# Gated cross-attention with layer norm, followed by a gated feed-forward block

A Trainium2 kernel in raw Bass, and a series of changes to it. Each change is traced through the code, then its result is given.

The kernel handles eight batch blocks, and each engine runs its own fixed list of stages, such as `PE_ORDER` and `ACT_ORDER`, once per block. Jobs and start lists, with some stages of round 0, prepare the keys, values and weights. In each later round but the last, the attention of one block overlaps the feed-forward of the block before it and the preparation of the next. Most matmul operands are split into a high and a low part, written by ScalarE and by VectorE or GpSimd, and the products are summed in PSUM banks that the stages share. SP issues the loads, the stores and the in-place copies of the feed-forward weights. Counting semaphores alone order the engines and the DMAs, and separate end lists finish the last block tile by tile.

## The inputs

The reference program's inputs, by name, type and shape:

~~~text
x: float32 [8, 256, 256]
ctx_1024: float32 [8, 77, 256]
L0_xattn_ln_gamma: float32 [256]
L0_xattn_ln_beta: float32 [256]
L0_xattn_w_q: float32 [256, 1024]
L0_xattn_w_kv: float32 [256, 2048]
L0_xattn_w_out: float32 [1024, 256]
L0_xattn_b_out: float32 [256]
L0_xattn_gate: float32 [1]
L0_ffn_w_gate: int32 [768, 256]
L0_ffn_w_up: int32 [768, 256]
L0_ffn_w_down: int32 [256, 768]
~~~

## The kernel

This version passes the check below. Parts that the changes do not touch are left out, as marked.

~~~python
from contextlib import ExitStack
import concourse.bass as bass
from concourse import mybir
F32 = mybir.dt.float32
F32R = mybir.dt.float32r
I32 = mybir.dt.int32
ACT = mybir.ActivationFunctionType
ALU = mybir.AluOpType
AXIS_X = mybir.AxisListType.X
P = 128
BANK = 512
HEADS = 16
EPS = 1e-5
RSQRT_SEED = 0x5F3759DF
HOISTED = 2
MISC_BANKS = (6, 7, 3)
SCORE_BANKS = (0, 1, 2)
LAST_BANKS = (1, 2, 4, 5, 0, 7)
LAST_X1T_BANKS = (0, 6)
LAST_DOWN_BANKS = (3, 6)
PE_ORDER = "T0 S2 T1 X1T S3 V0 XT G0 G1 G2 T2 G3 S0 T3 G4 G5 V1 S1 O0 O1 D0 D1".split()
DVE_ORDER = "LN1 M2 LN Z2 X1 M3 O0 H0 Z3 H1 H2 M0 H3 H4 O1 Z0 H5 M1 R0 Z1 R1 AG Y0 Y1".split()
ACT_ORDER = "Ta C0 C1 E2 X1 O0 X WO t0 t1 E3 t2 h0 C2 Tb t3 h1 C3 h2 t4 E0 h3 O1 h4 t5 h5 E1".split()
POOL_ORDER = "P2 Ta X h0 P3 B WO h1 h2 h3 h4 Tb P0 h5 P1 XS2".split()
SP_ORDER = "RES V LN WD OUT".split()
PE_END = "O0.7 O1.7 xa D0.7 ga0 ga1 ga2 ga3 ga4 ga5 xb D1.7 gb0 gb1 gb2 gb3 gb4 gb5 da db".split()
ACT_END = "xa ta0 ta1 ha0 ta2 ha1 ta3 ha2 ta4 ha3 ta5 xb ha4 tb0 ha5 tb1 hb0 tb2 hb1 tb3 hb2 tb4 hb3 tb5 hb4 hb5".split()
DVE_END = ("R0.7 na0 na1 na2 na3 na4 na5 na6 na7 na8 na9 na10 na11 la R1.7 xa nb0 nb1 nb2 Y0.7 nb3 nb4 Ha0 nb5 nb6 Ha1 nb7 nb8 Ha2 "
           "nb9 nb10 nb11 lb Ha3 Ha4 xb Ha5 Hb0 Y1.7 Hb1 Hb2 Hb3 Hb4 Hb5 ya yb").split()
POOL_END = "ha0 ha1 ha2 ha3 ha4 ha5 hb0 hb1 hb2 hb3 hb4 hb5".split()
PE_START = "v0 XT v1 v2 v3 S0 v4 FL S1 v5 v6 v7 v8 v9".split()
ACT_START = "Ta X v0 v1 v2 v3 Tb v4 E0 v5 TG E1 v6 v7 v8 v9".split()
DVE_START = "LN B0 B1 B2 BC M0 BR s4 M1 Z0 Z1 s5 s6 s7 BI".split()
POOL_START = "XS F0 F1 F2 Ta X Tb P0 P1".split()
ACT_TS = "1 3 5 6 8 10 12 13 15".split()
STATS_AFTER = "k2 w0 w1 k3 k4 w2 t2 t3".split()
V_BANKS = (4, 5, None, 2, 3, 4, 5, 4, 3, None)
FIRST_X = 4
CTX_FIRST = 3
WARM_UP = (8, 2)
EXACT = 4096.0
QUANT = 1.0 / 127.0
def xattn_ffn_kernel(nc, x, ctx_in, ln_gamma, ln_beta, w_q, w_kv, w_out, b_out, gate,
                     w_gate, w_up, w_down, out):
    B, S, D = x.shape
    K = ctx_in.shape[1]
    INNER = w_q.shape[1]
    DH = INNER // HEADS
    HID = w_gate.shape[0]
    DC = D // P
    NT = S // P
    IC = INNER // P
    FC = HID // P
    HK = HEADS * K
    HG = HEADS // 2
    HB = HG // 2
    CR = B * K
    RC = (CR + P - 1) // P
    HALF = B // 2
    HC = HALF * K
    SCALE = DH ** -0.5
    NU = 2 * NT
    GK = HG * K
    BK = HB * K
    Q = NT * P
    WP = 4
    WK_AT = (0, 1, 2, 4, 6, IC)
    VS = 4
    LN_STEPS = 2 + 9
    X_STEPS = 4 + 12
# ... lines 71 to 74 left out
    v_scratch = nc.dram_tensor("v_scratch", (CR, INNER), F32, kind="Internal").ap()
    whole, weights_in, parts_in, before_loop = ExitStack(), ExitStack(), ExitStack(), ExitStack()
    with whole:
        def sem(name):
            return whole.enter_context(nc.semaphore(name))
        def sb(name, shape, dt=F32, where=whole):
            return where.enter_context(nc.sbuf_tensor(name, shape, dt))
# ... lines 82 to 164 left out
        ps = whole.enter_context(nc.psum_tensor("ps", [P, 8, BANK], F32))
# ... lines 166 to 220 left out
        def wait(eng, s, value):
            if isinstance(value, int) and value <= 0:
                return
            eng.wait_ge(s, value)
# ... lines 225 to 253 left out
        def job_of(token):
            if token[0] == "v":
                return first_v + int(token[1:])
# ... lines 257 to 268 left out
        def evacuated(eng, n):
            if n in by_act:
                eng.wait_ge(s_act, by_act[n])
            if n in by_dve:
                eng.wait_ge(s_dve, by_dve[n])
        def residual_of(b, ago=0):
            return stream[:, (b + ago) % 2]
        def x_room(b):
            return x_ln[:] if b == 0 else x_rooms[:, (b - 1) % 4 * NT:((b - 1) % 4 + 1) * NT, :]
        def score_bank(b, u, r):
            return SCORE_BANKS[(2 * NU * b + 2 * u + r) % len(SCORE_BANKS)]
        def last(b):
            return isinstance(b, int) and b == B
        def hid_of(b, f):
            return t_all[:, 0, f, 0:Q] if last(b) else hid[:, f % 2, :]
        def tanh_of(b, f):
            return t_all[:, 1, f, 0:Q] if last(b) else tanh_g[:, f % 2, :]
        def gate_up_psum(b, f):
            return ps[:, LAST_BANKS[f], :] if last(b) else ps[:, bank[f"G{f}"], :]
        def tile(t):
            return slice(t * P, (t + 1) * P)
        def count_in_tile(t, f):
            return FC * (B - 1) + FC * t + f + 1
        def down_psum(b, t):
            return ps[:, LAST_DOWN_BANKS[t] if last(b) else bank[f"D{t}"], 0:D]
        def x1t_psum(t):
            return ps[:, LAST_X1T_BANKS[t], 0:DC * P].rearrange("p (c q) -> p c q", c=DC)
        def rows(r):
            return min(P, CR - r * P)
# ... lines 298 to 308 left out
        def v_slot(r):
            return r if r < VS else VS - 2
# ... lines 311 to 342 left out
        def start(order, stages):
            for name in order:
                part, fn, *args = stages.get(name, (None, None))
                if part == "start":
                    fn(*args)
                elif part == "next":
                    fn(0, *args)
                else:
                    stages["job"](job_of(name))
        def finish(order, stages):
            for token in order:
                name, _, b = token.partition(".")
                part, fn, *args = stages[name]
                if b:
                    fn(int(b), *args)
                else:
                    fn(*args)
# ... lines 360 to 374 left out
        def first_round(order, stages):
            body(order, stages, 0, ffn=False)
        def other_rounds(order, stages, later=()):
            for b in range(1, B - 1):
                body(order, stages, b)
            body(order, stages, B - 1, nxt=False, later=later)
        block = whole.enter_context(nc.Block())
        @block.sync
        def _(sp):
            def weights_in_place(i):
                if i == 1:
                    sp.wait_ge(s_wol, 1)
                if i == 2:
                    sp.wait_ge(s_ln, 2 * X_STEPS)
                for f in range(FC // 2):
                    evacuated(sp, first_f + i * FC // 2 + f)
                sp.dma_start((wg, wu, wd)[i][:].bitcast(F32), (wg_t, wu_t, wd_t)[i][:]).then_inc(s_wf[i], 16)
            def load_res(b):
                if isinstance(b, int) and b == 0:
                    sp.wait_ge(s_job, last_v + 1)
                if isinstance(b, int) and b == 1:
                    sp.wait_ge(s_wf[0], 16)
                if not (isinstance(b, int) and b < 2):
                    sp.wait_ge(y_out, 16 * (b - 1))
                sp.dma_start(residual_of(b), x_dram[:, b]).then_inc(xres_in, 16)
            def load_ln(n):
                if n < B:
                    sp.wait_ge(xhat_done, NT * n)
                    sp.dma_start(x_ln[:], x_dram[:, n]).then_inc(xln_in, 16)
            def store(b):
                if last(b):
                    for t in range(NT):
                        sp.wait_ge(y_done, NT * (b - 1) + t + 1)
                        sp.dma_start(out_dram[:, b - 1, t], residual_of(b, 1)[:, t]).then_inc(y_out, 16)
                    return
                sp.wait_ge(y_done, NT * b)
                sp.dma_start(out_dram[:, b - 1], residual_of(b, 1)).then_inc(y_out, 16)
            def load_v(n):
                if isinstance(n, int) and n == 1:
                    weights_in_place(0)
                    weights_in_place(1)
                    for s in s_vrow:
                        sp.wait_ge(s, 16)
                wait(sp, pv_done, NU * n)
                sp.dma_start(v[:], v_scratch.rearrange("(b k) n -> b k n", k=K)[n]).then_inc(v_in, 16)
            w_kv_rows = w_kv.rearrange("(c p) n -> p c n", p=P)
            whole_rows = ctx_rows[0:(RC - 1) * P, :].rearrange("(r p) d -> p r d", p=P)
            sp.dma_start(ctx_raw[:, 0:CTX_FIRST, :], whole_rows[:, 0:CTX_FIRST, :]).then_inc(s_ctx[0], 16)
            for i in range(WP):
                cols = slice(i * INNER // WP, (i + 1) * INNER // WP)
                sp.dma_start(wk_raw[:, :, cols], w_kv_rows[:, :, cols]).then_inc(s_wk[i], 16)
                if i == 0:
                    sp.dma_start(ctx_raw[:, CTX_FIRST:RC - 1, :], whole_rows[:, CTX_FIRST:RC - 1, :]).then_inc(s_ctx[1], 16)
                    sp.dma_start(ctx_raw[0:rows(RC - 1), RC - 1, :], ctx_rows[(RC - 1) * P:CR, :]).then_inc(s_ctx[1], 16)
            sp.dma_start(wq_raw[:], w_q.rearrange("(c p) n -> p c n", p=P)).then_inc(s_in["wq"], 16)
            def load_room(b):
                sp.dma_start(x_room(b), x_dram[:, b]).then_inc(s_xs[(b - 1) % 4], 16)
# ... lines 432 to 438 left out
            sp.dma_start(gamma[:], ln_gamma.rearrange("(c p) -> p c", p=P),
                          allow_slow_non_contiguous=True).then_inc(s_in["small"], 16)
            sp.dma_start(beta[:], ln_beta.rearrange("(c p) -> p c", p=P),
                          allow_slow_non_contiguous=True).then_inc(s_in["small"], 16)
            sp.dma_start(tgate[:], gate.rearrange("(a n) -> a n", a=1).to_broadcast([P, 1])).then_inc(s_in["small"], 16)
            sp.dma_start(bias[:], b_out.rearrange("(a n) -> a n", a=1).to_broadcast([P, D])).then_inc(s_in["small"], 16)
# ... lines 445 to 449 left out
            load_ln(1)
            for r in range(RC):
                for n in range(2):
                    evacuated(sp, first_v + 2 * r + n)
                sp.dma_start(v_scratch[r * P:r * P + rows(r), :],
                             v_out[0:rows(r), v_slot(r), :]).then_inc(s_vrow[r], 16)
                if r == 1:
                    sp.wait_ge(s_vrow[0], 16)
                    load_v(0)
            stages = {"RES": ("now", load_res), "LN": ("next", lambda n: load_ln(n + 1)), "WD": ("first", weights_in_place, 2),
                      "OUT": ("ffn", store), "V": ("next", load_v)}
            first_round(SP_ORDER, stages)
            other_rounds(SP_ORDER, stages)
            body(SP_ORDER, stages, B, now=False, nxt=False)
            sp.wait_ge(y_out, 16 * (B - 1 + NT))
        @block.tensor
        def _(pe):
            mm = nc.tensor.matmul
            def job(n):
# ... lines 469 to 482 left out
                if kind == "k":
                    i = j[1]
                    if i in WK_AT:
                        pe.wait_ge(s_wkl, WK_AT.index(i) + 1)
                    ws = slice(i * P, (i + 1) * P)
                    for n2 in range(2):
# ... lines 489 to 541 left out
                ins.then_inc(s_job, 1)
            def warm_up(at, times):
                for _ in range(times):
                    mm(ps[:, at, 0:P], ident[:], ident[:], start=True, stop=True)
            def transpose_largest():
                pe.wait_ge(s_row, 1)
                pe.wait_ge(xn_done, DC)
                nc.tensor.transpose(ps[0:1, bank["XT"], 0:P], largest_row[:], ident[:]).then_inc(s_rows, 1)
# ... lines 550 to 555 left out
            def claim(b, name):
                if isinstance(b, int) and b < 0:
                    return
                user = last_user(b, name)
                if user:
                    pe.wait_ge(*user)
            def scores(b, u):
                g, t = divmod(u, NT)
                if u == 0:
                    pe.wait_ge(xnhi_done, b + 1)
                if t == 0:
                    pe.wait_ge(thi_done, 2 * b + g + 1)
                if isinstance(b, int) and b == 0 and u == 1:
                    evacuated(pe, first_v + V_BANKS.index(SCORE_BANKS[2]))
                qs = slice(t * P, (t + 1) * P)
                for r in range(2):
                    o = ps[:, score_bank(b, u, r), 0:BK]
                    wait(pe, sub_done, 2 * NU * b + 2 * u + r + 1 - len(SCORE_BANKS))
                    cols = slice((g * HG + r * HB) * K, (g * HG + (r + 1) * HB) * K)
                    for c in range(DC):
                        mm(o, xn_hi[:, c, qs], t_hi[:, c, cols], start=c == 0, stop=False)
                    if t == 0 and r == 0:
                        pe.wait_ge(tlo_done, 2 * b + g + 1)
                    for c in range(DC):
                        mm(o, xn_hi[:, c, qs], t_lo[:, c, cols], start=False, stop=False)
                    if u == 0 and r == 0:
                        pe.wait_ge(xnlo_done, b + 1)
                    for c in range(DC):
                        ins = mm(o, xn_lo[:, c, qs], t_hi[:, c, cols], start=False, stop=c == DC - 1)
                    ins.then_inc(scores_done, 1)
            def transpose_probs(b, g, t):
                u = NT * g + t
                pe.wait_ge(probs_done, NU * b + u + 1)
                if isinstance(b, int) and b == 0 and u == 0:
                    for at in (4, 5):
                        evacuated(pe, last_v - V_BANKS[::-1].index(at))
                for q in range(2):
                    m = 2 * t + q
                    if m < 2:
                        wait(pe, olo_done, NU * b + 2 * g + m - 1)
                    else:
                        pe.wait_ge(pt_copied, 8 * b + 4 * g + m - 1)
                    for h in range(HB):
                        hh = q * HB + h
                        ins = nc.tensor.transpose(ps_p[0:K, m % 2, h * P:(h + 1) * P],
# ... lines 601 to 614 left out
            def transpose_x(n):
                pe.wait_ge(xhat_done, NT * (n + 1))
                if isinstance(n, int) and n == 0:
                    evacuated(pe, last_t)
                if isinstance(n, int) and n == 1:
                    pe.wait_ge(s_flag, 1)
                claim(n - 1, "XT")
                for c in range(DC):
                    for t in range(NT):
                        ins = nc.tensor.transpose(ps[:, bank["XT"], c * Q + t * P:c * Q + (t + 1) * P],
                                                  x_hat[:, t, c * P:(c + 1) * P], ident[:])
                ins.then_inc(xt_done, 1)
            def transpose_x1(b):
                pe.wait_ge(x1hat_done, NT * b)
                for c in range(DC):
                    for t in range(NT):
                        ins = nc.tensor.transpose(ps[:, bank["X1T"], c * Q + t * P:c * Q + (t + 1) * P],
                                                  x1_hat[:, t, c * P:(c + 1) * P], ident[:])
                ins.then_inc(x2t_done, 1)
            def transpose_x1_tile(t):
                pe.wait_ge(x1hat_done, NT * (B - 1) + t + 1)
                if t == 1:
                    pe.wait_ge(x1_done, NT * B)
                for c in range(DC):
                    ins = nc.tensor.transpose(x1t_psum(t)[:, c, :], x1_hat[:, t, c * P:(c + 1) * P], ident[:])
                ins.then_inc(x2t_done, 1)
            def whole(ap, general):
                return ap.bitcast(F32) if general else ap
            def gate_up(b, f, general):
                if f == 0:
                    pe.wait_ge(s_wf[0], 16)
                    pe.wait_ge(s_wf[1], 16)
                    pe.wait_ge(x2hi_done, b)
                claim(b, f"G{f}")
                fs = slice(f * P, (f + 1) * P)
                o = gate_up_psum(b, f)
                for w, at in ((wg, 0), (wu, Q)):
                    for x2 in (x2_hi, x2_lo):
                        if f == 0 and at == 0 and x2 is x2_lo:
                            pe.wait_ge(x2lo_done, b)
                        for c in range(DC):
                            ins = mm(o[:, at:at + Q], whole(w[:, c, fs], general), whole(x2[:, c, :], general),
                                     start=x2 is x2_hi and c == 0, stop=x2 is x2_lo and c == DC - 1)
                ins.then_inc(gu_done, 1)
            def gate_up_tile(t, f, general):
                if f == 0:
                    pe.wait_ge(x2hi_done, B + t)
                if t == 1:
                    pe.wait_ge(hid_done, count_in_tile(0, f))
                elif LAST_BANKS[f] == bank["D0"]:
                    pe.wait_ge(y_done, NT * (B - 2) + 1)
                fs = slice(f * P, (f + 1) * P)
                o = gate_up_psum(B, f)
                for w, at in ((wg, t * P), (wu, Q + t * P)):
                    for x2 in (x2_hi, x2_lo):
                        if f == 0 and w is wg and x2 is x2_lo:
                            pe.wait_ge(x2lo_done, B + t)
                        for c in range(DC):
                            ins = mm(o[:, at:at + P], whole(w[:, c, fs], general), whole(x2[:, c, tile(t)], general),
                                     start=x2 is x2_hi and c == 0, stop=x2 is x2_lo and c == DC - 1)
                ins.then_inc(gu_done, 1)
            def down_tile(t, general):
                if t == 0:
                    pe.wait_ge(y_done, NT * (B - 1))
                o = ps[:, LAST_DOWN_BANKS[t], 0:D]
                for f in range(FC):
                    pe.wait_ge(hhi_done, count_in_tile(t, f))
                    mm(o, whole(h_hi[:, f, tile(t)], general), whole(wd[:, f, :], general), start=f == 0, stop=False)
                    pe.wait_ge(hlo_done, count_in_tile(t, f))
                    ins = mm(o, whole(h_lo[:, f, tile(t)], general), whole(wd[:, f, :], general), start=False, stop=f == FC - 1)
                ins.then_inc(down_done, 1)
            def down(b, t, general):
                if t == 0:
                    pe.wait_ge(s_wf[2], 16)
                claim(b, f"D{t}")
                o = ps[:, bank[f"D{t}"], 0:D]
                ts = slice(t * P, (t + 1) * P)
                for f in range(FC):
                    if t == 0:
                        pe.wait_ge(hhi_done, FC * (b - 1) + f + 1)
                    mm(o, whole(h_hi[:, f, ts], general), whole(wd[:, f, :], general), start=f == 0, stop=False)
                    if t == 0:
                        pe.wait_ge(hlo_done, FC * (b - 1) + f + 1)
                    ins = mm(o, whole(h_lo[:, f, ts], general), whole(wd[:, f, :], general), start=False, stop=f == FC - 1)
                ins.then_inc(down_done, 1)
            def project(b, t):
# ... lines 701 to 713 left out
                ins.then_inc(proj_done, 1)
            def stages_of(general):
                stages = {"X1T": ("ffn", transpose_x1), "XT": ("next", transpose_x)}
                for u in range(NU):
                    stages[f"S{u}"] = ("next" if u < HOISTED else "now", scores, u)
                    stages[f"T{u}"] = ("now", transpose_probs, u // NT, u % NT)
                for t in range(NT):
                    stages[f"V{t}"] = ("now", values, t)
                    stages[f"D{t}"] = ("ffn", down, t, general)
                    stages[f"O{t}"] = ("now", project, t)
                for f in range(FC):
                    stages[f"G{f}"] = ("ffn", gate_up, f, general)
                stages["job"], stages["fill"] = job, lambda name: job(stand_in[name])
                for t in range(NT):
                    stages["x" + "ab"[t]] = ("start", transpose_x1_tile, t)
                    stages["d" + "ab"[t]] = ("start", down_tile, t, general)
                    for f in range(FC):
                        stages["g" + "ab"[t] + str(f)] = ("start", gate_up_tile, t, f, general)
                stages["FL"] = ("start", transpose_largest)
                return stages
            start(PE_START, stages_of(False))
            pe.wait_ge(s_flag, 2)
            inexact_here = pe.value_load(inexact[0:1, 0:1])
            with pe.If(inexact_here > 0):
                first_round(PE_ORDER, stages_of(True))
                other_rounds(PE_ORDER, stages_of(True), PE_END)
                finish(PE_END, stages_of(True))
            with pe.Else():
                first_round(PE_ORDER, stages_of(False))
                other_rounds(PE_ORDER, stages_of(False), PE_END)
                finish(PE_END, stages_of(False))
        @block.scalar
        def _(act):
            def copy(n):
                act.wait_ge(s_job, n + 1)
                if n < first_t:
                    for part in parts(n):
                        ins = nc.scalar.copy(part[1], part[0])
                    ins.then_inc(s_act, 1)
                else:
                    if jobs[n][0] == "v" and jobs[n][1] == VS:
                        act.wait_ge(s_vrow[v_slot(VS)], 16)
                    nc.scalar.copy(target(n), psum_of(n)).then_inc(s_act, 1)
            def wk_part(i):
                cols = slice(WK_AT[i] * P, WK_AT[i + 1] * P)
                act.wait_ge(s_wk[WK_AT[i] * WP // IC], 16)
                nc.scalar.copy(wk_hi[:, :, cols], wk_raw[:, :, cols]).then_inc(s_wkh, 1)
            def wout_hi():
                act.wait_ge(s_in["wo"], 16)
                act.wait_ge(s_job, last_v + 1)
                nc.scalar.copy(wo_hi[:], wo_raw[:]).then_inc(s_woh, 1)
            for n in act_jobs:
                if n < first_v:
# ... lines 767 to 773 left out
            def tanh_of_gate():
                act.wait_ge(s_in["small"], 64)
                nc.scalar.activation(tgate[:], tgate[:], ACT.Tanh).then_inc(s_tgate, 1)
            def exponentials(b, u):
                act.wait_ge(sub_done, 2 * (NU * b + u + 1))
                nc.scalar.activation(probs[:, u, :], probs[:, u, :], ACT.Exp, scale=SCALE).then_inc(exp_done, 1)
            def copy_pt(b, g, t):
                for q in range(2):
# ... lines 782 to 813 left out
            def affine_x(n):
# ... lines 815 to 820 left out
                for c in range(DC):
                    nc.scalar.activation(xn[:, c, :], ps[:, bank["XT"], c * Q:(c + 1) * Q], ACT.Identity,
                                         scale=gamma[:, c:c + 1], bias=beta[:, c:c + 1]).then_inc(xn_done, 1)
                act.wait_ge(xn_done, DC * (n + 1))
                if not (isinstance(n, int) and n == 0):
                    act.wait_ge(scores_done, 2 * NU * n)
                nc.scalar.copy(xn_hi[:], xn[:]).then_inc(xnhi_done, 1)
            def split_x2(b):
                act.wait_ge(x2t_done, b)
                nc.scalar.copy(x2_hi[:], ps[:, bank["X1T"], :].rearrange("p (c q) -> p c q", c=DC)).then_inc(x2hi_done, 1)
            def split_x2_tile(t):
                act.wait_ge(x2t_done, B + t)
                nc.scalar.copy(x2_hi[:, :, tile(t)], x1t_psum(t)).then_inc(x2hi_done, 1)
            def tanh_tile(t, f):
                act.wait_ge(gu_done, count_in_tile(t, f))
                nc.scalar.activation(tanh_of(B, f)[:, tile(t)], gate_up_psum(B, f)[:, tile(t)], ACT.Tanh,
                                     scale=QUANT / 2).then_inc(tanh_done, 1)
            def split_h_tile(t, f):
                act.wait_ge(hid_done, count_in_tile(t, f))
                nc.scalar.copy(h_hi[:, f, tile(t)], hid_of(B, f)[:, tile(t)]).then_inc(hhi_done, 1)
            def tanh(b, f):
                act.wait_ge(gu_done, FC * (b - 1) + f + 1)
                if f >= 2:
                    act.wait_ge(gated, FC * (b - 1) + f - 1)
                nc.scalar.activation(tanh_of(b, f), gate_up_psum(b, f)[:, 0:Q], ACT.Tanh,
                                     scale=QUANT / 2).then_inc(tanh_done, 1)
            def split_h(b, f):
                if b == 1 and f == 0:
                    act.wait_ge(s_wf[2], 16)
                act.wait_ge(hid_done, FC * (b - 1) + f + 1)
                nc.scalar.copy(h_hi[:, f, :], hid_of(b, f)).then_inc(hhi_done, 1)
            stages = {"X1": ("ffn", split_x2), "X": ("next", affine_x),
                      "Ta": ("next", split_t, 0), "Tb": ("next", split_t, 1)}
            for u in range(NU):
                stages[f"E{u}"] = ("next" if u < HOISTED else "now", exponentials, u)
                stages[f"C{u}"] = ("now", copy_pt, u // NT, u % NT)
            for g in range(2):
                stages[f"O{g}"] = ("now", copy_o, g)
            for f in range(FC):
                stages[f"t{f}"] = ("ffn", tanh, f)
                stages[f"h{f}"] = ("ffn", split_h, f)
            for t in range(NT):
                stages["x" + "ab"[t]] = ("start", split_x2_tile, t)
                for f in range(FC):
                    stages["t" + "ab"[t] + str(f)] = ("start", tanh_tile, t, f)
                    stages["h" + "ab"[t] + str(f)] = ("start", split_h_tile, t, f)
            stages["job"], stages["WO"], stages["TG"] = copy, ("first", wout_hi), ("start", tanh_of_gate)
            start(ACT_START, stages)
            first_round(ACT_ORDER, stages)
            other_rounds(ACT_ORDER, stages, ACT_END)
            finish(ACT_END, stages)
        @block.gpsimd
        def _(pool):
            nc.gpsimd.memset(ident[:], 0.0).then_inc(s_ident0, 1)
            pool.wait_ge(s_ident0, 1)
            nc.gpsimd.affine_select(out=ident[:], in_=ident[:], compare_op=ALU.not_equal, fill=1.0,
                                    base=0, pattern=[[-1, P]], channel_multiplier=1).then_inc(s_ident, 1)
            for i, value in enumerate((EPS, -0.5, 1.5)):
                nc.gpsimd.memset(consts[:, i, :], value).then_inc(consts_set, 1)
            for i in range(len(WK_AT) - 1):
                cols = slice(WK_AT[i] * P, WK_AT[i + 1] * P)
                pool.wait_ge(s_wkh, i + 1)
                nc.gpsimd.tensor_tensor(wk_lo[:, :, cols], wk_raw[:, :, cols], wk_hi[:, :, cols].bitcast(F32),
                                        ALU.subtract).then_inc(s_wkl, 1)
            pool.wait_ge(s_in["wv"], 16)
            nc.gpsimd.tensor_copy(wv_hi, wv_raw[:]).then_inc(s_wvh, 1)
            pool.wait_ge(s_wvh, 1)
            nc.gpsimd.tensor_tensor(wv_lo, wv_raw[:], wv_hi.bitcast(F32), ALU.subtract).then_inc(s_wvl, 1)
            steps = [0]
            def step(ins):
                steps[0] += 1
                ins.then_inc(s_ln, 1)
                if steps[0] % X_STEPS > 0:
                    pool.wait_ge(s_ln, steps[0])
            def x_scales(first, end):
                pool.wait_ge(consts_set, 3)
                pool.wait_ge(s_aggr, NT * end)
                at = slice(NT * first, NT * end)
                step(nc.gpsimd.tensor_copy(mean1[:, at], mv1[:, at, 0]))
                step(nc.gpsimd.tensor_scalar(var1[:, at], mv1[:, at, 1], 1.0 + EPS, EPS * EPS, ALU.mult, ALU.add))
                rsqrt(step, rstd1[:, at], var1[:, at], half1[:, at], tmp1[:, at])
                assert steps[0] % X_STEPS == 0
            def to_float(i):
                name, raw = (("wg", wg_raw), ("wu", wu_raw), ("wd", wd_raw))[i]
                pool.wait_ge(s_in[name], 16)
                nc.gpsimd.tensor_copy(raw[:], raw[:].bitcast(I32)).then_inc(s_float[i], 1)
            def wout_lo():
                pool.wait_ge(s_woh, 1)
                nc.gpsimd.tensor_tensor(wo_lo[:], wo_raw[:], wo_hi[:].bitcast(F32), ALU.subtract).then_inc(s_wol, 1)
            def normalise(b, u):
                pool.wait_ge(rec_done, NU * b + u + 1)
                p = probs[:, u, :].rearrange("p (h k) -> p h k", k=K)
                nc.gpsimd.tensor_tensor(p, p, total[:, u, :].unsqueeze(2).to_broadcast([P, HG, K]),
                                        ALU.mult).then_inc(probs_done, 1)
            def split_t(n, g):
                pool.wait_ge(thi_done, 2 * n + g + 1)
                cols = slice(g * GK, (g + 1) * GK)
                nc.gpsimd.tensor_tensor(t_lo[:, :, cols], t_all[:, :, n, cols], t_hi[:, :, cols].bitcast(F32),
                                        ALU.subtract).then_inc(tlo_done, 1)
            def split_xn(n):
                pool.wait_ge(xnhi_done, n + 1)
                nc.gpsimd.tensor_tensor(xn_lo[:], xn[:], xn_hi[:].bitcast(F32), ALU.subtract).then_inc(xnlo_done, 1)
            def split_h(b, f):
                if b == 1 and f == 0:
                    pool.wait_ge(s_wf[2], 16)
                pool.wait_ge(hhi_done, FC * (b - 1) + f + 1)
                nc.gpsimd.tensor_tensor(h_lo[:, f, :], hid_of(b, f), h_hi[:, f, :].bitcast(F32),
                                        ALU.subtract).then_inc(hlo_done, 1)
            def split_h_tile(t, f):
                pool.wait_ge(hhi_done, count_in_tile(t, f))
                nc.gpsimd.tensor_tensor(h_lo[:, f, tile(t)], hid_of(B, f)[:, tile(t)], h_hi[:, f, tile(t)].bitcast(F32),
                                        ALU.subtract).then_inc(hlo_done, 1)
            def bias_x(b):
                if isinstance(b, int) and b == 0:
                    pool.wait_ge(s_bias, 1)
                pool.wait_ge(xres_in, 16 * (b + 1))
                nc.gpsimd.tensor_tensor(residual_of(b), residual_of(b), bias[:].unsqueeze(1).to_broadcast([P, NT, D]),
                                        ALU.add).then_inc(xres_biased, 1)
# ... lines 939 to 955 left out
        def _(dve):
            def copy(n):
                dve.wait_ge(s_job, n + 1)
                if n < first_t:
                    dve.wait_ge(s_act, by_act[n])
                    for psum, hi, lo in parts(n):
                        ins = nc.vector.tensor_tensor(lo, psum, hi.bitcast(F32), ALU.subtract)
                    ins.then_inc(s_dve, 1)
                else:
                    nc.vector.tensor_copy(target(n), psum_of(n)).then_inc(s_dve, 1)
# ... lines 966 to 976 left out
            def stats_of(b):
                for t in range(NT):
                    stat(NT * b + t)
            def gated_bias():
                dve.wait_ge(s_tgate, 1)
                nc.vector.tensor_scalar(bias[:], bias[:], tgate[:, 0:1], None, ALU.mult).then_inc(s_bias, 1)
            def largest_weight(i):
                dve.wait_ge(s_float[i], 1)
                raw = (wg_raw, wu_raw, wd_raw)[i]
                nc.vector.tensor_reduce(largest[:, i:i + 1], raw[:].rearrange("p a b -> p (a b)"), AXIS_X, ALU.max,
                                        apply_absolute_value=True).then_inc(s_large[i], 1)
            def largest_of_partition():
                for s in s_large:
                    dve.wait_ge(s, 1)
                nc.vector.reduce_max(largest_row[:], largest[:], AXIS_X).then_inc(s_row, 1)
            def exactness():
                dve.wait_ge(s_rows, 1)
                nc.vector.reduce_max(largest_of_all[:], ps[0:1, bank["XT"], 0:P], AXIS_X).then_inc(s_flag, 1)
                dve.wait_ge(s_flag, 1)
                nc.vector.tensor_scalar(inexact[:], largest_of_all[:], EXACT, None, ALU.is_gt).then_inc(s_flag, 1)
# ... lines 997 to 1019 left out
            def sums(b, u):
                dve.wait_ge(exp_done, NU * b + u + 1)
                if not (isinstance(b, int) and b == 0):
                    dve.wait_ge(probs_done, NU * (b - 1) + u + 1)
                nc.vector.reduce_sum(total[:, u, :], probs[:, u, :].rearrange("p (h k) -> p h k", k=K),
                                     AXIS_X).then_inc(sum_done, 1)
                dve.wait_ge(sum_done, NU * b + u + 1)
                nc.vector.reciprocal(total[:, u, :], total[:, u, :]).then_inc(rec_done, 1)
            def split_o(b, g):
                for i in range(2):
                    n = 2 * g + i
                    dve.wait_ge(ohi_done, NU * b + n + 1)
                    if n == 0:
                        wait(dve, proj_done, NT * b)
                    nc.vector.tensor_tensor(o_lo[:, 2 * n:2 * n + 2, :],
                                            ps_p[:, i, :].rearrange("p (i q) -> p i q", i=2),
                                            o_hi[:, 2 * n:2 * n + 2, :].bitcast(F32), ALU.subtract).then_inc(olo_done, 1)
            def split_x2(b):
                dve.wait_ge(x2hi_done, b)
                nc.vector.tensor_tensor(x2_lo[:], ps[:, bank["X1T"], :].rearrange("p (c q) -> p c q", c=DC),
                                        x2_hi[:].bitcast(F32), ALU.subtract).then_inc(x2lo_done, 1)
            def hidden(b, f):
# ... lines 1042 to 1048 left out
                nc.vector.tensor_tensor(hid_of(b, f), hid_of(b, f), gate_up_psum(b, f)[:, Q:2 * Q],
                                        ALU.mult).then_inc(hid_done, 1)
            def normalise_x(n):
                if n in (0, FIRST_X):
# ... lines 1053 to 1061 left out
            def result(b, t):
                dve.wait_ge(down_done, NT * (b - 1) + t + 1)
                x1 = residual_of(b, 1)[:, t, :]
                nc.vector.scalar_tensor_tensor(x1, down_psum(b, t), 0.5 * QUANT ** 3, x1, ALU.mult, ALU.add).then_inc(y_done, 1)
            def residual(b, t):
                dve.wait_ge(proj_done, NT * b + t + 1)
                if t == 0:
                    dve.wait_ge(xres_biased, b + 1)
                x1 = residual_of(b)[:, t, :]
                nc.vector.scalar_tensor_tensor(x1, ps[:, bank[f"O{t}"], 0:D], tgate[:, 0:1], x1,
                                               ALU.mult, ALU.add).then_inc(x1_done, 1)
                dve.wait_ge(x1_done, NT * b + t + 1)
                nc.vector.bn_stats(stats[:, t, :], x1).then_inc(stat_done, 1)
            def aggregate(b):
                if b == B - 1:
                    return
                dve.wait_ge(stat_done, NT * (b + 1))
                nc.vector.memset(spare[:], 0.0).then_inc(spare_cleared, 1)
                for t in range(NT):
                    nc.vector.bn_aggr(mv[:, t, :], stats[:, t, :]).then_inc(aggr_done, 1)
                norm_scale(b)
            def norm_scale(b):
                dve.wait_ge(aggr_done, NT * (b + 1))
                done = [LN_STEPS * b]
                def step(ins):
                    done[0] += 1
                    ins.then_inc(ln_step, 1)
                    if done[0] < LN_STEPS * (b + 1):
                        dve.wait_ge(ln_step, done[0])
                step(nc.vector.tensor_scalar(var_eps[:], mv[:, :, 1], EPS, None, ALU.add))
                step(nc.vector.tensor_scalar(rstd[:].bitcast(I32), var_eps[:].bitcast(I32), -0.5, RSQRT_SEED,
                                             ALU.mult, ALU.add))
                for i in range(3):
                    step(nc.vector.tensor_tensor(tmp[:], rstd[:], rstd[:], ALU.mult))
                    step(nc.vector.scalar_tensor_tensor(tmp[:], tmp[:], -0.5, var_eps[:], ALU.mult, ALU.mult))
                    step(nc.vector.scalar_tensor_tensor(rstd[:], tmp[:], 1.5, rstd[:], ALU.add, ALU.mult))
                assert done[0] == LN_STEPS * (b + 1)
            def normalise_x1(b):
                dve.wait_ge(ln_step, LN_STEPS * (b + 1))
                for t in range(NT):
                    nc.vector.tensor_scalar(x1_hat[:, t, :], residual_of(b)[:, t, :], mv[:, t, 0:1], rstd[:, t:t + 1],
                                            ALU.subtract, ALU.mult).then_inc(x1hat_done, 1)
            def scale_step_tile(t, i):
                col = slice(t, t + 1)
                done = LN_STEPS * (B - 1 + t)
                if i == 0:
                    dve.wait_ge(stat_done, NT * (B - 1) + t + 1)
                    nc.vector.bn_aggr(mv[:, t, :], stats[:, t, :]).then_inc(aggr_done, 1)
                    return
                if i == 1:
                    dve.wait_ge(aggr_done, NT * (B - 1) + t + 1)
                    nc.vector.tensor_scalar(var_eps[:, col], mv[:, col, 1], EPS, None, ALU.add).then_inc(ln_step, 1)
                    return
                dve.wait_ge(ln_step, done + i - 1)
                if i == 2:
                    nc.vector.tensor_scalar(rstd[:, col].bitcast(I32), var_eps[:, col].bitcast(I32), -0.5, RSQRT_SEED,
                                            ALU.mult, ALU.add).then_inc(ln_step, 1)
                elif i % 3 == 0:
                    nc.vector.tensor_tensor(tmp[:, col], rstd[:, col], rstd[:, col], ALU.mult).then_inc(ln_step, 1)
                elif i % 3 == 1:
                    nc.vector.scalar_tensor_tensor(tmp[:, col], tmp[:, col], -0.5, var_eps[:, col], ALU.mult,
                                                   ALU.mult).then_inc(ln_step, 1)
                else:
                    nc.vector.scalar_tensor_tensor(rstd[:, col], tmp[:, col], 1.5, rstd[:, col], ALU.add,
                                                   ALU.mult).then_inc(ln_step, 1)
            def normalise_x1_tile(t):
                dve.wait_ge(ln_step, LN_STEPS * (B + t))
                nc.vector.tensor_scalar(x1_hat[:, t, :], residual_of(B, 1)[:, t, :], mv[:, t, 0:1], rstd[:, t:t + 1],
                                        ALU.subtract, ALU.mult).then_inc(x1hat_done, 1)
            def split_x2_tile(t):
                dve.wait_ge(x2hi_done, B + t)
                nc.vector.tensor_tensor(x2_lo[:, :, tile(t)], x1t_psum(t), x2_hi[:, :, tile(t)].bitcast(F32),
                                        ALU.subtract).then_inc(x2lo_done, 1)
            def hidden_tile(t, f):
                n = count_in_tile(t, f)
                h, psum = hid_of(B, f)[:, tile(t)], gate_up_psum(B, f)
                dve.wait_ge(tanh_done, n)
                nc.vector.scalar_tensor_tensor(h, tanh_of(B, f)[:, tile(t)], 1.0, psum[:, tile(t)], ALU.add,
                                               ALU.mult).then_inc(gated, 1)
                dve.wait_ge(gated, n)
                nc.vector.tensor_tensor(h, h, psum[:, Q + t * P:Q + (t + 1) * P], ALU.mult).then_inc(hid_done, 1)
            stages = {"X1": ("ffn", split_x2), "LN": ("next", normalise_x), "AG": ("now", aggregate),
                      "LN1": ("ffn", lambda b: normalise_x1(b - 1))}
# ... lines 1145 to 1174 left out
_INS = ["x", "ctx_1024", "L0_xattn_ln_gamma", "L0_xattn_ln_beta", "L0_xattn_w_q", "L0_xattn_w_kv",
        "L0_xattn_w_out", "L0_xattn_b_out", "L0_xattn_gate", "L0_ffn_w_gate", "L0_ffn_w_up", "L0_ffn_w_down"]
def kernel(**inputs):
# ... lines 1178 to 1182 left out
    for name in _INS:
        a = np.ascontiguousarray(inputs[name])
        arrays[f"in_{name}"] = a
        args.append(nc.dram_tensor(f"in_{name}", a.shape, mybir.dt.from_np(a.dtype), kind="ExternalInput").ap())
    shape = arrays["in_x"].shape
    args.append(nc.dram_tensor("out", shape, F32, kind="ExternalOutput").ap())
# ... lines 1189 to 1192 left out
~~~

## The check

Each version is built for the chip and then run in the instruction-level simulator with its race detector on. The run must end, and the outputs must be finite and agree with the reference within bounds. A version can fail by a data race (a PSUM bank conflict among them), a semaphore race, a deadlock, NaN or inf, wrong values, a read of memory that it has not written, or a refusal by the build. The simulator fills memory that was never written with NaN and refuses most reads of bytes that still belong to an earlier tile.

## Change 1, to the kernel above

This one passes the check and is taken as given; some later changes start from it.

~~~diff
--- before.py
+++ after.py
@@ -845,8 +845,6 @@
                 nc.scalar.activation(tanh_of(b, f), gate_up_psum(b, f)[:, 0:Q], ACT.Tanh,
                                      scale=QUANT / 2).then_inc(tanh_done, 1)
             def split_h(b, f):
-                if b == 1 and f == 0:
-                    act.wait_ge(s_wf[2], 16)
                 act.wait_ge(hid_done, FC * (b - 1) + f + 1)
                 nc.scalar.copy(h_hi[:, f, :], hid_of(b, f)).then_inc(hhi_done, 1)
             stages = {"X1": ("ffn", split_x2), "X": ("next", affine_x),
~~~

## Change 2, to the kernel above

~~~diff
--- before.py
+++ after.py
@@ -921,8 +921,6 @@
                 pool.wait_ge(xnhi_done, n + 1)
                 nc.gpsimd.tensor_tensor(xn_lo[:], xn[:], xn_hi[:].bitcast(F32), ALU.subtract).then_inc(xnlo_done, 1)
             def split_h(b, f):
-                if b == 1 and f == 0:
-                    pool.wait_ge(s_wf[2], 16)
                 pool.wait_ge(hhi_done, FC * (b - 1) + f + 1)
                 nc.gpsimd.tensor_tensor(h_lo[:, f, :], hid_of(b, f), h_hi[:, f, :].bitcast(F32),
                                         ALU.subtract).then_inc(hlo_done, 1)
~~~

The change removes the GpSimd wait on `s_wf[2]` that preceded the first subtraction into `h_lo` in `split_h`. Two things are to be checked: whether the wait on `hhi_done` places the first write of `h_lo` after the `weights_in_place(2)` transfer wherever they share bytes, and whether `down` reads `wd` only after `s_wf[2]` reaches 16.

`split_h(1, 0)` on ScalarE still runs `act.wait_ge(s_wf[2], 16)` ahead of its copy into `h_hi`, and the 16 increments of `s_wf[2]` come from the engines of the `weights_in_place(2)` transfer as each finishes. `h0` is the first of the `h` stages in `ACT_ORDER`, so that copy raises `hhi_done` to 1. The GpSimd subtraction for block 1 and `f` 0 waits `hhi_done` for FC * 0 + 0 + 1 = 1. It therefore starts after a copy that itself started after the full 16. The writes for `f` 1 to 5 wait for 2 to 6. Any bytes that `h_lo` shares with `wd_t` have been read by then.

`down(1, 0)` runs `pe.wait_ge(s_wf[2], 16)` under `t == 0`, before its first matmul on `wd`. `PE_ORDER` puts `D0` before `D1`, and `down_tile` stands in `PE_END` behind `D0.7`. Matmuls on TensorE start in program order, so every read of `wd` follows that wait, in both branches of `pe.If`. Neither place needs the GpSimd wait.

Verdict: it passes the check.

Result: the version passed the check.

## Change 3, on top of change 1

~~~diff
--- before.py
+++ after.py
@@ -22,7 +22,7 @@
 DVE_ORDER = "LN1 M2 LN Z2 X1 M3 O0 H0 Z3 H1 H2 M0 H3 H4 O1 Z0 H5 M1 R0 Z1 R1 AG Y0 Y1".split()
 ACT_ORDER = "Ta C0 C1 E2 X1 O0 X WO t0 t1 E3 t2 h0 C2 Tb t3 h1 C3 h2 t4 E0 h3 O1 h4 t5 h5 E1".split()
 POOL_ORDER = "P2 Ta X h0 P3 B WO h1 h2 h3 h4 Tb P0 h5 P1 XS2".split()
-SP_ORDER = "RES V LN WD OUT".split()
+SP_ORDER = "RES V LN OUT".split()
 PE_END = "O0.7 O1.7 xa D0.7 ga0 ga1 ga2 ga3 ga4 ga5 xb D1.7 gb0 gb1 gb2 gb3 gb4 gb5 da db".split()
 ACT_END = "xa ta0 ta1 ha0 ta2 ha1 ta3 ha2 ta4 ha3 ta5 xb ha4 tb0 ha5 tb1 hb0 tb2 hb1 tb3 hb2 tb4 hb3 tb5 hb4 hb5".split()
 DVE_END = ("R0.7 na0 na1 na2 na3 na4 na5 na6 na7 na8 na9 na10 na11 la R1.7 xa nb0 nb1 nb2 Y0.7 nb3 nb4 Ha0 nb5 nb6 Ha1 nb7 nb8 Ha2 "
@@ -34,7 +34,7 @@
 POOL_START = "XS F0 F1 F2 Ta X Tb P0 P1".split()
 ACT_TS = "1 3 5 6 8 10 12 13 15".split()
 STATS_AFTER = "k2 w0 w1 k3 k4 w2 t2 t3".split()
-V_BANKS = (4, 5, None, 2, 3, 4, 5, 4, 3, None)
+V_BANKS = (4, 5, None, 2, 3, 4, 5, None, 4, 5)
 FIRST_X = 4
 CTX_FIRST = 3
 WARM_UP = (8, 2)
@@ -417,6 +417,8 @@
                         sp.wait_ge(s, 16)
                 wait(sp, pv_done, NU * n)
                 sp.dma_start(v[:], v_scratch.rearrange("(b k) n -> b k n", k=K)[n]).then_inc(v_in, 16)
+                if isinstance(n, int) and n == 1:
+                    weights_in_place(2)
             w_kv_rows = w_kv.rearrange("(c p) n -> p c n", p=P)
             whole_rows = ctx_rows[0:(RC - 1) * P, :].rearrange("(r p) d -> p r d", p=P)
             sp.dma_start(ctx_raw[:, 0:CTX_FIRST, :], whole_rows[:, 0:CTX_FIRST, :]).then_inc(s_ctx[0], 16)
@@ -456,7 +458,7 @@
                 if r == 1:
                     sp.wait_ge(s_vrow[0], 16)
                     load_v(0)
-            stages = {"RES": ("now", load_res), "LN": ("next", lambda n: load_ln(n + 1)), "WD": ("first", weights_in_place, 2),
+            stages = {"RES": ("now", load_res), "LN": ("next", lambda n: load_ln(n + 1)),
                       "OUT": ("ffn", store), "V": ("next", load_v)}
             first_round(SP_ORDER, stages)
             other_rounds(SP_ORDER, stages)
@@ -566,7 +568,9 @@
                 if t == 0:
                     pe.wait_ge(thi_done, 2 * b + g + 1)
                 if isinstance(b, int) and b == 0 and u == 1:
-                    evacuated(pe, first_v + V_BANKS.index(SCORE_BANKS[2]))
+                    for n in range(first_v, last_v + 1):
+                        if V_BANKS[n - first_v] in (2, 3):
+                            evacuated(pe, n)
                 qs = slice(t * P, (t + 1) * P)
                 for r in range(2):
                     o = ps[:, score_bank(b, u, r), 0:BK]
@@ -587,8 +591,8 @@
                 u = NT * g + t
                 pe.wait_ge(probs_done, NU * b + u + 1)
                 if isinstance(b, int) and b == 0 and u == 0:
-                    for at in (4, 5):
-                        evacuated(pe, last_v - V_BANKS[::-1].index(at))
+                    for n in range(last_v - 2, last_v + 1):
+                        evacuated(pe, n)
                 for q in range(2):
                     m = 2 * t + q
                     if m < 2:
@@ -919,8 +923,6 @@
                 pool.wait_ge(xnhi_done, n + 1)
                 nc.gpsimd.tensor_tensor(xn_lo[:], xn[:], xn_hi[:].bitcast(F32), ALU.subtract).then_inc(xnlo_done, 1)
             def split_h(b, f):
-                if b == 1 and f == 0:
-                    pool.wait_ge(s_wf[2], 16)
                 pool.wait_ge(hhi_done, FC * (b - 1) + f + 1)
                 nc.gpsimd.tensor_tensor(h_lo[:, f, :], hid_of(b, f), h_hi[:, f, :].bitcast(F32),
                                         ALU.subtract).then_inc(hlo_done, 1)
@@ -1097,7 +1099,7 @@
             def normalise_x1(b):
                 dve.wait_ge(ln_step, LN_STEPS * (b + 1))
                 for t in range(NT):
-                    nc.vector.tensor_scalar(x1_hat[:, t, :], residual_of(b)[:, t, :], mv[:, t, 0:1], rstd[:, t:t + 1],
+                    nc.vector.tensor_scalar(x1_hat[:, t, :], residual_of(b, 1)[:, t, :], mv[:, t, 0:1], rstd[:, t:t + 1],
                                             ALU.subtract, ALU.mult).then_inc(x1hat_done, 1)
             def scale_step_tile(t, i):
                 col = slice(t, t + 1)
~~~

The change moves `weights_in_place(2)` into `load_v`, reassigns `V_BANKS` with matching waits, drops the GpSimd wait on `s_wf[2]`, and makes `normalise_x1` read `residual_of(b, 1)`. Two things are to be checked: whether the first write of `h_lo` touches no bytes the `s_wf[2]` transfer may still use, and whether `normalise_x1` reads the residual slot that `mv` and `rstd` describe.

SP now issues the `wd_t` to `wd` transfer inside `load_v(1)`, ahead of `load_ln(2)`. Both move 128 partitions over all 16 engines, and the Trainium skill's page "DMA: Bandwidth & Descriptors" states that a semaphore increment lands after every earlier write of its engine. `XT` of round 1 waits `xhat_done` for 6, block 2's rows from that load, and precedes `G0`. From `G0`, `gu_done`, `hid_done` and `hhi_done` lead to the first `h_lo` write, so this place holds.

`residual(0, t)` feeds `bn_stats` from `residual_of(0)`, which is `stream[:, 0]`; `mv` and `rstd` follow from it. `LN1` already subtracts one, so round 1 calls `normalise_x1(0)`, which now reads `residual_of(0, 1)`, `stream[:, 1]`. That slot's first writer is `load_res(1)`, held back by `s_wf[0]` until the transfer out of `wg_t` is over. `LN1` opens `DVE_ORDER` and waits only `ln_step` for 11, no count of that load. It reads `stream` bytes that still belong to `wg_t`, which the simulator refuses. Once loaded, the slot would hold block 1 under block 0's statistics.

Verdict: it reads memory that it has not written, or goes out of bounds.

Result: the version read memory that it had not written, or went out of bounds.

~~~text
RuntimeError: Attempt to read data for sbuf tensor stream (id: 71) accessed memory that's potentially conflicting with
  - wg_t (line 81, 
~~~

## Change 4, on top of change 2

~~~diff
--- before.py
+++ after.py
@@ -22,7 +22,7 @@
 DVE_ORDER = "LN1 M2 LN Z2 X1 M3 O0 H0 Z3 H1 H2 M0 H3 H4 O1 Z0 H5 M1 R0 Z1 R1 AG Y0 Y1".split()
 ACT_ORDER = "Ta C0 C1 E2 X1 O0 X WO t0 t1 E3 t2 h0 C2 Tb t3 h1 C3 h2 t4 E0 h3 O1 h4 t5 h5 E1".split()
 POOL_ORDER = "P2 Ta X h0 P3 B WO h1 h2 h3 h4 Tb P0 h5 P1 XS2".split()
-SP_ORDER = "RES V LN WD OUT".split()
+SP_ORDER = "RES V LN OUT".split()
 PE_END = "O0.7 O1.7 xa D0.7 ga0 ga1 ga2 ga3 ga4 ga5 xb D1.7 gb0 gb1 gb2 gb3 gb4 gb5 da db".split()
 ACT_END = "xa ta0 ta1 ha0 ta2 ha1 ta3 ha2 ta4 ha3 ta5 xb ha4 tb0 ha5 tb1 hb0 tb2 hb1 tb3 hb2 tb4 hb3 tb5 hb4 hb5".split()
 DVE_END = ("R0.7 na0 na1 na2 na3 na4 na5 na6 na7 na8 na9 na10 na11 la R1.7 xa nb0 nb1 nb2 Y0.7 nb3 nb4 Ha0 nb5 nb6 Ha1 nb7 nb8 Ha2 "
@@ -34,7 +34,7 @@
 POOL_START = "XS F0 F1 F2 Ta X Tb P0 P1".split()
 ACT_TS = "1 3 5 6 8 10 12 13 15".split()
 STATS_AFTER = "k2 w0 w1 k3 k4 w2 t2 t3".split()
-V_BANKS = (4, 5, None, 2, 3, 4, 5, 4, 3, None)
+V_BANKS = (4, 5, None, 2, 3, 4, 5, 2, 3, None)
 FIRST_X = 4
 CTX_FIRST = 3
 WARM_UP = (8, 2)
@@ -417,6 +417,8 @@
                         sp.wait_ge(s, 16)
                 wait(sp, pv_done, NU * n)
                 sp.dma_start(v[:], v_scratch.rearrange("(b k) n -> b k n", k=K)[n]).then_inc(v_in, 16)
+                if isinstance(n, int) and n == 1:
+                    weights_in_place(2)
             w_kv_rows = w_kv.rearrange("(c p) n -> p c n", p=P)
             whole_rows = ctx_rows[0:(RC - 1) * P, :].rearrange("(r p) d -> p r d", p=P)
             sp.dma_start(ctx_raw[:, 0:CTX_FIRST, :], whole_rows[:, 0:CTX_FIRST, :]).then_inc(s_ctx[0], 16)
@@ -456,7 +458,7 @@
                 if r == 1:
                     sp.wait_ge(s_vrow[0], 16)
                     load_v(0)
-            stages = {"RES": ("now", load_res), "LN": ("next", lambda n: load_ln(n + 1)), "WD": ("first", weights_in_place, 2),
+            stages = {"RES": ("now", load_res), "LN": ("next", lambda n: load_ln(n + 1)),
                       "OUT": ("ffn", store), "V": ("next", load_v)}
             first_round(SP_ORDER, stages)
             other_rounds(SP_ORDER, stages)
@@ -566,7 +568,9 @@
                 if t == 0:
                     pe.wait_ge(thi_done, 2 * b + g + 1)
                 if isinstance(b, int) and b == 0 and u == 1:
-                    evacuated(pe, first_v + V_BANKS.index(SCORE_BANKS[2]))
+                    evacuated(pe, first_v + V_BANKS.index(2))
+                if isinstance(b, int) and b == 0 and u == 2:
+                    evacuated(pe, last_v - V_BANKS[::-1].index(2))
                 qs = slice(t * P, (t + 1) * P)
                 for r in range(2):
                     o = ps[:, score_bank(b, u, r), 0:BK]
@@ -845,8 +849,6 @@
                 nc.scalar.activation(tanh_of(b, f), gate_up_psum(b, f)[:, 0:Q], ACT.Tanh,
                                      scale=QUANT / 2).then_inc(tanh_done, 1)
             def split_h(b, f):
-                if b == 1 and f == 0:
-                    act.wait_ge(s_wf[2], 16)
                 act.wait_ge(hid_done, FC * (b - 1) + f + 1)
                 nc.scalar.copy(h_hi[:, f, :], hid_of(b, f)).then_inc(hhi_done, 1)
             stages = {"X1": ("ffn", split_x2), "X": ("next", affine_x),
~~~

The change moves `weights_in_place(2)` into `load_v`, puts job `v7` in bank 2, adjusts the waits in `scores`, and drops the ScalarE wait on `s_wf[2]`. Two things are to be checked: whether `v7` writes bank 2 only after the scores of `S1` there are read, and whether `h_hi` and `h_lo` are first written clear of the `s_wf[2]` transfer.

`V_BANKS[7]` is now 2, and `PE_START` runs `S1 v5 v6 v7`. `S1` puts its first scores in `score_bank(0, 1, 0)`, entry 2 % 3 of `SCORE_BANKS`, also bank 2. They are the third scores that `scores_done` counts, and VectorE reads them in `M1`. What hands a score bank on is the wait on `sub_done` in `scores`. `S1` asks for at most 1; the request for 3, which is 4 + 1 + 1 - 3, is in `S2`, in `PE_ORDER`, behind `v7`. The two waits of the diff concern only evacuated jobs, `v3` before `S1` and `v7` before `S2`. So `v7` writes bank 2 with nothing holding it behind VectorE's read. The Trainium skill's page "PSUM — Partial Sum Buffer" states that such a pair is not arbitrated but raises a collision error.

The `wd` transfer now precedes `load_ln(2)` on the same 16 engines, so that load's increments land behind it. `xhat_done` at 6, then `XT`, `G0`, `hid_done` and `hhi_done` order `h_hi` and `h_lo`. This place holds, but it lies in round 1, after the conflict in bank 2.

Verdict: it fails with a data race.

Result: the version failed with a data race.

~~~text
PsumBankConflict: PSUM bank conflict (core 0): DVE READ(ps) and the earlier PE WRITE(ps) both use PSUM bank 2, partitions 0-31, and nothing orders them: the earlier instruction is PE instruction #401 and engine DVE is only synchronized with PE instructions through #377. Two engines may not access one 2048-byte PSUM bank within the same 32-partition quadrant at the same time, reads included and whether or not their bytes overlap (here partitions 0-127 on PE and 0-127 on DVE): the bank is one single-ported RAM per partition and the hardware does not arbitrate. On trn2 the NEFF runs to completion and NRT reports TRAINIUM_NC_ERROR_TYPE_PSUM_COLLISION (NRT_EXEC_COMPLETED_WITH_ERR, code 1004), a colliding read can return corrupted data and a colliding Activation or DVE write is mostly dropped; measured for every pairing of a PE write, an Activation read or write and a DVE read or write in one block, clean across quadrants and across banks. Order the two with a semaphore wait, or put them on different banks. (neuron-cc's scheduler fences such pairs, in a pass concourse does not run; Tile serializes the accesses to each PSUM bank.)
[cut]
~~~

## Change 5, to the kernel above

~~~diff
--- before.py
+++ after.py
@@ -566,7 +566,9 @@
                 if t == 0:
                     pe.wait_ge(thi_done, 2 * b + g + 1)
                 if isinstance(b, int) and b == 0 and u == 1:
-                    evacuated(pe, first_v + V_BANKS.index(SCORE_BANKS[2]))
+                    for n in range(first_v, last_v + 1):
+                        if V_BANKS[n - first_v] in (2, 3):
+                            evacuated(pe, n)
                 qs = slice(t * P, (t + 1) * P)
                 for r in range(2):
                     o = ps[:, score_bank(b, u, r), 0:BK]
@@ -587,8 +589,8 @@
                 u = NT * g + t
                 pe.wait_ge(probs_done, NU * b + u + 1)
                 if isinstance(b, int) and b == 0 and u == 0:
-                    for at in (4, 5):
-                        evacuated(pe, last_v - V_BANKS[::-1].index(at))
+                    for n in range(last_v - 2, last_v + 1):
+                        evacuated(pe, n)
                 for q in range(2):
                     m = 2 * t + q
                     if m < 2:
@@ -625,6 +627,8 @@
                                                   x_hat[:, t, c * P:(c + 1) * P], ident[:])
                 ins.then_inc(xt_done, 1)
             def transpose_x1(b):
+                if last(b):
+                    warm_up(0, WARM_UP[2])
                 pe.wait_ge(x1hat_done, NT * b)
                 for c in range(DC):
                     for t in range(NT):
~~~

The change widens the evacuation waits in `scores` and `transpose_probs` and adds a `warm_up` call to `transpose_x1` for the last block. Two things are to be checked: whether every job with 2 or 3 in `V_BANKS` is issued before `S1` in `PE_START`, and whether `WARM_UP[2]` exists wherever `transpose_x1` is built with `last(b)` true.

`V_BANKS` reads (4, 5, None, 2, 3, 4, 5, 4, 3, None), so the new loop picks `v3`, `v4` and `v8`. `PE_START` runs `v3 S0 v4 FL S1 v5 v6 v7 v8 v9`: the first two come before `S1`, `v8` after it. `ACT_START` gives the copies of `v4`, `v5` and `v8` to ScalarE in that order, and `copy` waits `s_job` for the job's index plus one. TensorE therefore stands in `S1` until ScalarE has copied `v8`. ScalarE stands before `v5`, whose `s_job` increment TensorE would issue only after `S1`. Neither can move. VectorE's `M1` lacks the scores of `S1`, so `Z0` behind it never supplies the `rec_done` of 1 that GpSimd's `P0` awaits.

`WARM_UP` is (8, 2), so `WARM_UP[2]` would be an index error if evaluated. `last(b)` needs `b` equal to B = 8. TensorE takes `X1T` through `other_rounds`, where `b` ends at B - 1, and `PE_END` uses `transpose_x1_tile` through `xa` and `xb`. The bad index is never evaluated, the build goes through, and the circle at `S1` is a deadlock.

Verdict: it deadlocks.

Result: the version deadlocked.

~~~text
DeadlockException: Deadlock detected!
simulate(): machine quiescent with 59 timeline(s) still parked — deadlock:
  core 0 I-5651: parked on SemWait { wait: SyncWait { sync_type: semaphore, id: 124, ant_name: Some("job_done"), wait_mode: sem_ge_imm, wait_value: Some(55), wait_reg: None }, receive_overhead_ns: 8 }
  core 0 I-5653: parked on DeviceAcquire { device: Engine { engine: Activation, component: WAIT_STAGE }, role: OTHER, parts: DeviceParts { mask: 65535, mode: 0 } }
  core 0 I-5655: parked on DeviceAcquire { device: Engine { engine: Activation, component: WAIT_STAGE }, role: OTHER, parts: DeviceParts { mask: 65535, mode: 0 } }
  core 0 I-5657: parked on DeviceAcquire { device: Engine { engine: Activation, component: WAIT_STAGE }, role: OTHER, parts: DeviceParts { mask: 65535, mode: 0 } }
[cut]
~~~

## Change 6, on top of change 1

~~~diff
--- before.py
+++ after.py
@@ -22,7 +22,7 @@
 DVE_ORDER = "LN1 M2 LN Z2 X1 M3 O0 H0 Z3 H1 H2 M0 H3 H4 O1 Z0 H5 M1 R0 Z1 R1 AG Y0 Y1".split()
 ACT_ORDER = "Ta C0 C1 E2 X1 O0 X WO t0 t1 E3 t2 h0 C2 Tb t3 h1 C3 h2 t4 E0 h3 O1 h4 t5 h5 E1".split()
 POOL_ORDER = "P2 Ta X h0 P3 B WO h1 h2 h3 h4 Tb P0 h5 P1 XS2".split()
-SP_ORDER = "RES V LN WD OUT".split()
+SP_ORDER = "RES V LN OUT".split()
 PE_END = "O0.7 O1.7 xa D0.7 ga0 ga1 ga2 ga3 ga4 ga5 xb D1.7 gb0 gb1 gb2 gb3 gb4 gb5 da db".split()
 ACT_END = "xa ta0 ta1 ha0 ta2 ha1 ta3 ha2 ta4 ha3 ta5 xb ha4 tb0 ha5 tb1 hb0 tb2 hb1 tb3 hb2 tb4 hb3 tb5 hb4 hb5".split()
 DVE_END = ("R0.7 na0 na1 na2 na3 na4 na5 na6 na7 na8 na9 na10 na11 la R1.7 xa nb0 nb1 nb2 Y0.7 nb3 nb4 Ha0 nb5 nb6 Ha1 nb7 nb8 Ha2 "
@@ -34,7 +34,7 @@
 POOL_START = "XS F0 F1 F2 Ta X Tb P0 P1".split()
 ACT_TS = "1 3 5 6 8 10 12 13 15".split()
 STATS_AFTER = "k2 w0 w1 k3 k4 w2 t2 t3".split()
-V_BANKS = (4, 5, None, 2, 3, 4, 5, 4, 3, None)
+V_BANKS = (4, 5, None, 2, 3, 4, 5, None, 4, 5)
 FIRST_X = 4
 CTX_FIRST = 3
 WARM_UP = (8, 2)
@@ -417,6 +417,8 @@
                         sp.wait_ge(s, 16)
                 wait(sp, pv_done, NU * n)
                 sp.dma_start(v[:], v_scratch.rearrange("(b k) n -> b k n", k=K)[n]).then_inc(v_in, 16)
+                if isinstance(n, int) and n == 1:
+                    weights_in_place(2)
             w_kv_rows = w_kv.rearrange("(c p) n -> p c n", p=P)
             whole_rows = ctx_rows[0:(RC - 1) * P, :].rearrange("(r p) d -> p r d", p=P)
             sp.dma_start(ctx_raw[:, 0:CTX_FIRST, :], whole_rows[:, 0:CTX_FIRST, :]).then_inc(s_ctx[0], 16)
@@ -456,7 +458,7 @@
                 if r == 1:
                     sp.wait_ge(s_vrow[0], 16)
                     load_v(0)
-            stages = {"RES": ("now", load_res), "LN": ("next", lambda n: load_ln(n + 1)), "WD": ("first", weights_in_place, 2),
+            stages = {"RES": ("now", load_res), "LN": ("next", lambda n: load_ln(n + 1)),
                       "OUT": ("ffn", store), "V": ("next", load_v)}
             first_round(SP_ORDER, stages)
             other_rounds(SP_ORDER, stages)
@@ -566,7 +568,9 @@
                 if t == 0:
                     pe.wait_ge(thi_done, 2 * b + g + 1)
                 if isinstance(b, int) and b == 0 and u == 1:
-                    evacuated(pe, first_v + V_BANKS.index(SCORE_BANKS[2]))
+                    for n in range(first_v, last_v + 1):
+                        if V_BANKS[n - first_v] in (2, 3):
+                            evacuated(pe, n)
                 qs = slice(t * P, (t + 1) * P)
                 for r in range(2):
                     o = ps[:, score_bank(b, u, r), 0:BK]
@@ -587,8 +591,8 @@
                 u = NT * g + t
                 pe.wait_ge(probs_done, NU * b + u + 1)
                 if isinstance(b, int) and b == 0 and u == 0:
-                    for at in (4, 5):
-                        evacuated(pe, last_v - V_BANKS[::-1].index(at))
+                    for n in range(last_v - 2, last_v + 1):
+                        evacuated(pe, n)
                 for q in range(2):
                     m = 2 * t + q
                     if m < 2:
@@ -919,8 +923,6 @@
                 pool.wait_ge(xnhi_done, n + 1)
                 nc.gpsimd.tensor_tensor(xn_lo[:], xn[:], xn_hi[:].bitcast(F32), ALU.subtract).then_inc(xnlo_done, 1)
             def split_h(b, f):
-                if b == 1 and f == 0:
-                    pool.wait_ge(s_wf[2], 16)
                 pool.wait_ge(hhi_done, FC * (b - 1) + f + 1)
                 nc.gpsimd.tensor_tensor(h_lo[:, f, :], hid_of(b, f), h_hi[:, f, :].bitcast(F32),
                                         ALU.subtract).then_inc(hlo_done, 1)
~~~

The change moves `weights_in_place(2)` into `load_v`, reassigns `V_BANKS` with matching waits in `scores` and `transpose_probs`, and drops the GpSimd wait on `s_wf[2]`. Two things are to be checked: whether the waits of `weights_in_place(2)` can be met before `load_ln(2)` is issued, and whether the first write of `h_lo` touches no bytes the `s_wf[2]` transfer may still use.

`weights_in_place(2)` waits `s_ln` for 2 * 16 = 32 and for three `f` jobs. The jobs are fill work of round 0, run with `ffn=False`. The second 16 steps belong to `XS2`, which closes `POOL_ORDER`. Round 0's "next" stages treat block 1, whose `load_ln(1)` is issued before `first_round`. `load_res`, `load_v`, `load_ln` and `store` call no `load_room`, so all rooms are requested earlier too. Nothing awaited needs `load_ln(2)`. The bank waits also end: `v3` and `v4` precede `S1` in `PE_START`, and `v7` to `v9` precede `T0`; `v8` and `v9` are the last jobs that `V_BANKS` puts in banks 4 and 5, so the wait in `transpose_probs` covers both.

The `wd` transfer and `load_ln(2)` each cover 128 partitions, hence all 16 engines. The Trainium skill's page "DMA: Bandwidth & Descriptors" states that an engine's semaphore increment lands after all its earlier writes, so block 2's `x_ln` is announced after `wd_t` has been read. `XT` of round 1 waits `xhat_done` for 6, the rows made from that load, and stands before `G0`. `gu_done`, `hid_done` and `hhi_done`, each at 1, carry this order to the first `h_lo` write.

Verdict: it passes the check.

Result: the version passed the check.
